# Reordering of the windowed-attention pipeline in `local_layers`: score, output-transpose and value-projection steps across the tensor, scalar and vector engines

A Trainium2 kernel in raw Bass, reviewed for correctness before it was run.

## The reference

~~~python
import numpy as np
import jax
import jax.numpy as jnp
def _softmax(x, axis=-1):
    return jax.nn.softmax(x, axis=axis)
def _gelu(x):
    return jax.nn.gelu(x, approximate=True)
def _silu(x):
    return jax.nn.silu(x)
def _sigmoid(x):
    return jax.nn.sigmoid(x)
def _layernorm(x, axis=-1, eps=1e-05):
    m = jnp.mean(x, axis=axis, keepdims=True)
    v = jnp.var(x, axis=axis, keepdims=True)
    return (x - m) / jnp.sqrt(v + eps)
def _scatter_add(tgt, idx, src, axis=0):
    return tgt.at[idx].add(src)
def _segment_sum(src, seg, n):
    return jax.ops.segment_sum(src, seg, n)
kernel_name = 'mk_seq_postln_d1_jaxref_r4_56b29e'
def setup_inputs(seed: int=0):
    np.random.seed(seed)
    _w = jnp.asarray
    def _L0_attn_setup():
        import jax, jax.numpy as jnp
        import numpy as np
        EMB = 256
        H = 16
        D = EMB // H
        EPS = 1e-05
        SM_SCALE = 1.0
        CAUSAL = True
        NEG = -1e+30
        def _layernorm(t, g, b):
            m = jnp.mean(t, axis=-1, keepdims=True)
            v = jnp.mean(jnp.square(t - m), axis=-1, keepdims=True)
            return (t - m) * jax.lax.rsqrt(v + EPS) * g + b
        key = jax.random.key(seed)
        ks = jax.random.split(key, 8)
        N, L = (2, 512)
        x = jax.random.normal(ks[0], (N, L, EMB), dtype=jnp.float32)
        mask = jnp.ones((N, L), dtype=jnp.int32)
        s = 0.02
        Wq = jax.random.normal(ks[1], (EMB, EMB), dtype=jnp.float32) * s
        Wk = jax.random.normal(ks[2], (EMB, EMB), dtype=jnp.float32) * s
        Wv = jax.random.normal(ks[3], (EMB, EMB), dtype=jnp.float32) * s
        Wo = jax.random.normal(ks[4], (EMB, EMB), dtype=jnp.float32) * s
        bo = jnp.zeros((EMB,), dtype=jnp.float32)
        gq = jnp.ones((D,), dtype=jnp.float32)
        bq = jnp.zeros((D,), dtype=jnp.float32)
        gk = jnp.ones((D,), dtype=jnp.float32)
        bk = jnp.zeros((D,), dtype=jnp.float32)
        return {'x': x, 'mask': mask, 'Wq': Wq, 'Wk': Wk, 'Wv': Wv, 'gq': gq, 'bq': bq, 'gk': gk, 'bk': bk, 'Wo': Wo, 'bo': bo}
    _L0_attn_in = _L0_attn_setup()
    def _L0_ffn_setup():
        import jax, jax.numpy as jnp
        import numpy as np
        DIM = 256
        DEPTH = 2
        HEADS = 8
        DIM_HEAD = 64
        WINDOW = 128
        INNER = HEADS * DIM_HEAD
        HID = int(DIM * 4 * 2 / 3)
        B, N = (2, 2048)
        QK_SCALE = 8.0
        def shift_token(t):
            t1, t2 = jnp.split(t, 2, axis=-1)
            t2 = jnp.pad(t2, ((0, 0), (1, 0), (0, 0)))[:, :-1]
            return jnp.concatenate([t1, t2], axis=-1)
        def l2norm(t):
            return t / jnp.clip(jnp.linalg.norm(t, axis=-1, keepdims=True), 1e-12)
        def rotate_half(x):
            x1, x2 = jnp.split(x, 2, axis=-1)
            return jnp.concatenate([-x2, x1], axis=-1)
        def rotary_xpos(q, k):
            n = q.shape[-2]
            half_idx = jnp.arange(0, DIM_HEAD, 2, dtype=jnp.float32)
            inv_freq = 1.0 / 10000.0 ** (half_idx / DIM_HEAD)
            t = jnp.arange(n, dtype=jnp.float32)
            freqs = t[:, None] * inv_freq[None, :]
            freqs = jnp.concatenate([freqs, freqs], axis=-1)
            base = (half_idx + 0.4 * DIM_HEAD) / (1.4 * DIM_HEAD)
            power = (t - n // 2) / float(WINDOW // 2)
            scale = base[None, :] ** power[:, None]
            scale = jnp.concatenate([scale, scale], axis=-1)
            cos, sin = (jnp.cos(freqs), jnp.sin(freqs))
            q = q * cos * scale + rotate_half(q) * sin * scale
            k = k * cos / scale + rotate_half(k) * sin / scale
            return (q, k)
        def local_attention(q, k, v):
            b, h, n, d = q.shape
            w = n // WINDOW
            bq = q.reshape(b, h, w, WINDOW, d) * QK_SCALE
            bk = k.reshape(b, h, w, WINDOW, d)
            bv = v.reshape(b, h, w, WINDOW, d)
            def look_around(t):
                p = jnp.pad(t, ((0, 0), (0, 0), (1, 0), (0, 0), (0, 0)))
                return jnp.concatenate([p[:, :, :w], p[:, :, 1:]], axis=3)
            bk, bv = (look_around(bk), look_around(bv))
            bt = jnp.arange(n).reshape(w, WINDOW)
            btp = jnp.pad(bt, ((1, 0), (0, 0)), constant_values=-1)
            btk = jnp.concatenate([btp[:w], btp[1:]], axis=1)
            sim = jnp.einsum('bhwid,bhwjd->bhwij', bq, bk)
            i = bt[:, :, None]
            j = btk[:, None, :]
            mask = (i < j) | (i > j + WINDOW) | (j == -1)
            sim = jnp.where(mask, -jnp.finfo(sim.dtype).max, sim)
            attn = jax.nn.softmax(sim, axis=-1)
            out = jnp.einsum('bhwij,bhwjd->bhwid', attn, bv)
            return out.reshape(b, h, n, d)
        def _layer(x, wqkv, qs, ksc, wo, lg, lb, w1, b1, w2, b2):
            b, n, _ = x.shape
            h = shift_token(x)
            qkv = h @ wqkv
            q, k, v = jnp.split(qkv, 3, axis=-1)
            to_heads = lambda t: t.reshape(b, n, HEADS, DIM_HEAD).transpose(0, 2, 1, 3)
            q, k, v = (to_heads(q), to_heads(k), to_heads(v))
            q = l2norm(q) * qs
            k = l2norm(k) * ksc
            q, k = rotary_xpos(q, k)
            o = local_attention(q, k, v)
            o = o.transpose(0, 2, 1, 3).reshape(b, n, INNER)
            x = x + o @ wo
            h = shift_token(x)
            mu = h.mean(-1, keepdims=True)
            var = h.var(-1, keepdims=True)
            h = (h - mu) / jnp.sqrt(var + 1e-05) * lg + lb
            h = h @ w1 + b1
            a, g = jnp.split(h, 2, axis=-1)
            h = a * jax.nn.gelu(g, approximate=False)
            x = x + h @ w2 + b2
            return x
        key = jax.random.key(seed)
        ks = jax.random.split(key, 6)
        return {'x': jax.random.normal(ks[0], (B, N, DIM), jnp.float32), 'wqkv': jax.random.normal(ks[1], (DEPTH, DIM, 3 * INNER), jnp.float32) * 0.02, 'q_scale': jnp.ones((DEPTH, DIM_HEAD), jnp.float32), 'k_scale': jnp.ones((DEPTH, DIM_HEAD), jnp.float32), 'wo': jax.random.normal(ks[2], (DEPTH, INNER, DIM), jnp.float32) * 0.02, 'ln_g': jnp.ones((DEPTH, DIM), jnp.float32), 'ln_b': jnp.zeros((DEPTH, DIM), jnp.float32), 'w1': jax.random.normal(ks[3], (DEPTH, DIM, 2 * HID), jnp.float32) * 0.02, 'b1': jnp.zeros((DEPTH, 2 * HID), jnp.float32), 'w2': jax.random.normal(ks[4], (DEPTH, HID, DIM), jnp.float32) * 0.02, 'b2': jnp.zeros((DEPTH, DIM), jnp.float32)}
    _L0_ffn_in = _L0_ffn_setup()
    _d = {'L0_attn_x': _L0_attn_in['x'], 'L0_attn_mask': _L0_attn_in['mask'], 'L0_attn_Wq': _L0_attn_in['Wq'], 'L0_attn_Wk': _L0_attn_in['Wk'], 'L0_attn_Wv': _L0_attn_in['Wv'], 'L0_attn_gq': _L0_attn_in['gq'], 'L0_attn_bq': _L0_attn_in['bq'], 'L0_attn_gk': _L0_attn_in['gk'], 'L0_attn_bk': _L0_attn_in['bk'], 'L0_attn_Wo': _L0_attn_in['Wo'], 'L0_attn_bo': _L0_attn_in['bo'], 'L0_ffn_wqkv': _L0_ffn_in['wqkv'], 'L0_ffn_q_scale': _L0_ffn_in['q_scale'], 'L0_ffn_k_scale': _L0_ffn_in['k_scale'], 'L0_ffn_wo': _L0_ffn_in['wo'], 'L0_ffn_ln_g': _L0_ffn_in['ln_g'], 'L0_ffn_ln_b': _L0_ffn_in['ln_b'], 'L0_ffn_w1': _L0_ffn_in['w1'], 'L0_ffn_b1': _L0_ffn_in['b1'], 'L0_ffn_w2': _L0_ffn_in['w2'], 'L0_ffn_b2': _L0_ffn_in['b2']}
    _x0 = _d['L0_attn_x']
    _d['L0_attn_x'] = jax.random.normal(jax.random.fold_in(jax.random.key(seed), 1), (8, 1024, 256), dtype=_x0.dtype)
    del _x0
    return _d
def reference(L0_attn_x, L0_attn_mask, L0_attn_Wq, L0_attn_Wk, L0_attn_Wv, L0_attn_gq, L0_attn_bq, L0_attn_gk, L0_attn_bk, L0_attn_Wo, L0_attn_bo, L0_ffn_wqkv, L0_ffn_q_scale, L0_ffn_k_scale, L0_ffn_wo, L0_ffn_ln_g, L0_ffn_ln_b, L0_ffn_w1, L0_ffn_b1, L0_ffn_w2, L0_ffn_b2):
    def _L0_attn_ref(x, mask, Wq, Wk, Wv, gq, bq, gk, bk, Wo, bo):
        import jax, jax.numpy as jnp
        import numpy as np
        EMB = 256
        H = 16
        D = EMB // H
        EPS = 1e-05
        SM_SCALE = 1.0
        CAUSAL = True
        NEG = -1e+30
        def _layernorm(t, g, b):
            m = jnp.mean(t, axis=-1, keepdims=True)
            v = jnp.mean(jnp.square(t - m), axis=-1, keepdims=True)
            return (t - m) * jax.lax.rsqrt(v + EPS) * g + b
        N, L, _ = x.shape
        q = (x @ Wq.T).reshape(N, L, H, D).transpose(0, 2, 1, 3)
        k = (x @ Wk.T).reshape(N, L, H, D).transpose(0, 2, 1, 3)
        v = (x @ Wv.T).reshape(N, L, H, D).transpose(0, 2, 1, 3)
        q = _layernorm(q, gq, bq)
        k = _layernorm(k, gk, bk)
        scores = jnp.einsum('nhld,nhmd->nhlm', q, k) * SM_SCALE
        if CAUSAL:
            causal = jnp.tril(jnp.ones((L, L), dtype=bool))
            scores = jnp.where(causal, scores, NEG)
        attn = jax.nn.softmax(scores, axis=-1)
        out = jnp.einsum('nhlm,nhmd->nhld', attn, v)
        out = out.transpose(0, 2, 1, 3).reshape(N, L, EMB)
        return out @ Wo.T + bo
    def _L0_ffn_ref(x, wqkv, q_scale, k_scale, wo, ln_g, ln_b, w1, b1, w2, b2):
        import jax, jax.numpy as jnp
        import numpy as np
        DIM = 256
        DEPTH = 2
        HEADS = 8
        DIM_HEAD = 64
        WINDOW = 128
        INNER = HEADS * DIM_HEAD
        HID = int(DIM * 4 * 2 / 3)
        B, N = (2, 2048)
        QK_SCALE = 8.0
        def shift_token(t):
            t1, t2 = jnp.split(t, 2, axis=-1)
            t2 = jnp.pad(t2, ((0, 0), (1, 0), (0, 0)))[:, :-1]
            return jnp.concatenate([t1, t2], axis=-1)
        def l2norm(t):
            return t / jnp.clip(jnp.linalg.norm(t, axis=-1, keepdims=True), 1e-12)
        def rotate_half(x):
            x1, x2 = jnp.split(x, 2, axis=-1)
            return jnp.concatenate([-x2, x1], axis=-1)
        def rotary_xpos(q, k):
            n = q.shape[-2]
            half_idx = jnp.arange(0, DIM_HEAD, 2, dtype=jnp.float32)
            inv_freq = 1.0 / 10000.0 ** (half_idx / DIM_HEAD)
            t = jnp.arange(n, dtype=jnp.float32)
            freqs = t[:, None] * inv_freq[None, :]
            freqs = jnp.concatenate([freqs, freqs], axis=-1)
            base = (half_idx + 0.4 * DIM_HEAD) / (1.4 * DIM_HEAD)
            power = (t - n // 2) / float(WINDOW // 2)
            scale = base[None, :] ** power[:, None]
            scale = jnp.concatenate([scale, scale], axis=-1)
            cos, sin = (jnp.cos(freqs), jnp.sin(freqs))
            q = q * cos * scale + rotate_half(q) * sin * scale
            k = k * cos / scale + rotate_half(k) * sin / scale
            return (q, k)
        def local_attention(q, k, v):
            b, h, n, d = q.shape
            w = n // WINDOW
            bq = q.reshape(b, h, w, WINDOW, d) * QK_SCALE
            bk = k.reshape(b, h, w, WINDOW, d)
            bv = v.reshape(b, h, w, WINDOW, d)
            def look_around(t):
                p = jnp.pad(t, ((0, 0), (0, 0), (1, 0), (0, 0), (0, 0)))
                return jnp.concatenate([p[:, :, :w], p[:, :, 1:]], axis=3)
            bk, bv = (look_around(bk), look_around(bv))
            bt = jnp.arange(n).reshape(w, WINDOW)
            btp = jnp.pad(bt, ((1, 0), (0, 0)), constant_values=-1)
            btk = jnp.concatenate([btp[:w], btp[1:]], axis=1)
            sim = jnp.einsum('bhwid,bhwjd->bhwij', bq, bk)
            i = bt[:, :, None]
            j = btk[:, None, :]
            mask = (i < j) | (i > j + WINDOW) | (j == -1)
            sim = jnp.where(mask, -jnp.finfo(sim.dtype).max, sim)
            attn = jax.nn.softmax(sim, axis=-1)
            out = jnp.einsum('bhwij,bhwjd->bhwid', attn, bv)
            return out.reshape(b, h, n, d)
        def _layer(x, wqkv, qs, ksc, wo, lg, lb, w1, b1, w2, b2):
            b, n, _ = x.shape
            h = shift_token(x)
            qkv = h @ wqkv
            q, k, v = jnp.split(qkv, 3, axis=-1)
            to_heads = lambda t: t.reshape(b, n, HEADS, DIM_HEAD).transpose(0, 2, 1, 3)
            q, k, v = (to_heads(q), to_heads(k), to_heads(v))
            q = l2norm(q) * qs
            k = l2norm(k) * ksc
            q, k = rotary_xpos(q, k)
            o = local_attention(q, k, v)
            o = o.transpose(0, 2, 1, 3).reshape(b, n, INNER)
            x = x + o @ wo
            h = shift_token(x)
            mu = h.mean(-1, keepdims=True)
            var = h.var(-1, keepdims=True)
            h = (h - mu) / jnp.sqrt(var + 1e-05) * lg + lb
            h = h @ w1 + b1
            a, g = jnp.split(h, 2, axis=-1)
            h = a * jax.nn.gelu(g, approximate=False)
            x = x + h @ w2 + b2
            return x
        for l in range(DEPTH):
            x = _layer(x, wqkv[l], q_scale[l], k_scale[l], wo[l], ln_g[l], ln_b[l], w1[l], b1[l], w2[l], b2[l])
        return x
    x = L0_attn_x
    x = _layernorm(x + _L0_attn_ref(x, L0_attn_mask, L0_attn_Wq, L0_attn_Wk, L0_attn_Wv, L0_attn_gq, L0_attn_bq, L0_attn_gk, L0_attn_bk, L0_attn_Wo, L0_attn_bo), axis=-1)
    x = _layernorm(x + _L0_ffn_ref(x, L0_ffn_wqkv, L0_ffn_q_scale, L0_ffn_k_scale, L0_ffn_wo, L0_ffn_ln_g, L0_ffn_ln_b, L0_ffn_w1, L0_ffn_b1, L0_ffn_w2, L0_ffn_b2), axis=-1)
    return x
_drawn_inputs = setup_inputs
def setup_inputs(seed=0):
    import zlib
    import numpy as np
    out = dict(_drawn_inputs(seed))
    spreads = {'L0_attn_gq': (1.0, 0.6),
     'L0_attn_bq': (0.0, 0.8),
     'L0_attn_gk': (1.0, 0.6),
     'L0_attn_bk': (0.0, 0.8),
     'L0_attn_bo': (0.0, 0.1),
     'L0_ffn_q_scale': (1.0, 0.6),
     'L0_ffn_k_scale': (1.0, 0.6),
     'L0_ffn_ln_g': (1.0, 0.6),
     'L0_ffn_ln_b': (0.0, 0.8),
     'L0_ffn_b1': (0.0, 0.8),
     'L0_ffn_b2': (0.0, 0.1)}
    factors = {'L0_ffn_wqkv': 3.032, 'L0_ffn_wo': 2.915}
    for name, (base, spread) in spreads.items():
        noise = np.random.default_rng([zlib.crc32(name.encode()), seed]).standard_normal(out[name].shape)
        drawn = base * np.exp(spread * noise) if base else spread * noise
        out[name] = jnp.asarray(drawn.astype(out[name].dtype))
    for name, factor in factors.items():
        out[name] = (out[name] * factor).astype(out[name].dtype)
    return out
~~~

## The kernel before

This version passed the check below.

Parts that the change does not touch are left out, as marked.

~~~python
from contextlib import ExitStack
import concourse.bass as bass
from concourse import mybir
F32 = mybir.dt.float32
F32R = mybir.dt.float32r
BF16 = mybir.dt.bfloat16
ALU = mybir.AluOpType
ACT = mybir.ActivationFunctionType
AX = mybir.AxisListType
P = 128
BANK = 512
EPS = 1e-5
LEAD = P
def wait_alone(eng, sem, value, spare):
    eng.wait_ge(sem, value)
    eng.sem_inc(spare, 1)
def causal_attention(nc, x, w_qkv, w_out, ln_g, ln_b, b_out, ident_in, mask_in, x_mid):
    B, L, E = x.shape
    TILES = L // P
    KC = E // P
    D = 16
    GROUPS = 4
    HG = 4
    GW = 3 * HG * D
    QW = HG * D
    CH = BANK // P
    CHUNKS = TILES // CH
    UNITS = CHUNKS * HG * CH
    BLOCKS = CHUNKS * HG
    TCH = sum(-(-(i + 1) // CH) for i in range(TILES)) * HG
    NT = 3
    assert TCH % NT == 0
    with ExitStack() as ctx:
        def sb(name, shape, dt):
            return ctx.enter_context(nc.sbuf_tensor(name, shape, dt))
        def ps(name, shape, dt=F32):
            return ctx.enter_context(nc.psum_tensor(name, shape, dt))
        def sem(name):
            return ctx.enter_context(nc.semaphore(name))
# ... lines 40 to 62 left out
        NP = 2
# ... lines 64 to 75 left out
        S = [ps(f"a_S{i}", [P, 2 * BANK]) for i in range(2)]
        T = [ps(f"a_T{i}", [P, BANK]) for i in range(NT)]
        O = ps("a_O", [P, BANK])
# ... lines 79 to 111 left out
        tlo_done = sem("a_tlo_done")
        pv_done = sem("a_pv_done")
        ohi_done = sem("a_ohi_done")
        olo_done = sem("a_olo_done")
# ... lines 116 to 187 left out
        def _(pe):
            pe.wait_ge(w_ready, 2 * KC + 4)
            with pe.Fori(0, B) as b:
# ... lines 191 to 198 left out
                with pe.Fori(0, GROUPS) as g:
# ... lines 200 to 258 left out
                    def mix(v):
# ... lines 260 to 263 left out
                        for kt in range((c + 1) * CH):
                            off = max(0, kt - c * CH) * P
                            for a in (pT_hi[:, v % 2], pT_lo):
                                mm = pe.matmul(O[:, off:BANK], v_st[:, kt, j * P:(j + 1) * P], a[:, kt, off:BANK],
                                               start=(j == 0 and kt == 0 and a is not pT_lo),
                                               stop=(j == HG - 1 and kt == (c + 1) * CH - 1 and a is pT_lo))
                        mm.then_inc(pv_done, 1)
                    for q in range(UNITS + 3):
                        if q < UNITS:
# ... lines 273 to 287 left out
        def _(act):
            act.nop().then_inc(exp_done, 1)
            with act.Fori(0, B) as b:
# ... lines 291 to 294 left out
                with act.Fori(0, GROUPS) as g:
# ... lines 296 to 328 left out
                    def turned(q):
                        c, j, ii = unit[q]
                        v = q // CH
                        if v >= 2 and ii == 0:
                            act.wait_ge(pv_done, n * BLOCKS + v - 1)
                        for z in range(first_tch[q], first_tch[q + 1]):
                            _, k0, k1 = tch[z]
# ... lines 336 to 339 left out
                    def taken(c):
                        act.wait_ge(pv_done, n * BLOCKS + (c + 1) * HG)
                        act.activation(oT_hi[:, bass.ds(g, 1), c * BANK:(c + 1) * BANK], O[:, :],
                                       ACT.Copy).then_inc(ohi_done, 1)
# ... lines 344 to 353 left out
        def _(dve):
# ... lines 355 to 381 left out
            LINKS = 4
            with dve.Fori(0, B) as b:
# ... lines 384 to 388 left out
                with dve.Fori(0, GROUPS) as g:
# ... lines 390 to 402 left out
                    M = 2 * TILES * HG
# ... lines 404 to 431 left out
                    for z in range(1, 8, 2):
                        s, p, c = z // 4, z // 2 % 2, z % 2
                        dve.wait_ge(pt_done, n * 8 + z + 1)
                        dve.tensor_copy((qT, kT)[s][:, p, c * BANK:(c + 1) * BANK], pR[z % 4][:, :]).then_inc(pt_dve, 1)
                    def maximum(q):
                        c, j, ii = unit[q]
                        w = (c * CH + ii + 1) * P
# ... lines 439 to 444 left out
                    def turned(q):
                        c, j, ii = unit[q]
                        v = q // CH
                        if ii == 0 and v >= 1:
                            dve.wait_ge(pv_done, n * BLOCKS + v)
                        for z in range(first_tch[q], first_tch[q + 1]):
                            _, k0, k1 = tch[z]
# ... lines 452 to 461 left out
                    for q in range(UNITS + 4):
                        if q < UNITS:
                            maximum(q)
                        if 1 <= q < UNITS + 1:
                            total(q - 1)
# ... lines 467 to 490 left out
def local_layers(nc, xs, B, out, rot, rot_scale, w_qkv, w_out, ident_in, mask_in, ln_gb, w1, b1, w2, b2):
    LAYERS = 2
    L, E = out.shape[1], out.shape[2]
    H, D = 8, 64
    W = H * D
    KC = E // P
    OC = W // P
    TILES = L // P
    U = 4
    TURNS = TILES // U
    assert TURNS == 2
    TL = B * TILES
    NQ = B * TURNS
    HH = H // 2
    HID = w1.shape[3] // 2
    FT = -(-HID // P)
    FR = [min(P, HID - f * P) for f in range(FT)]
    GT = 4
    NG = L // P // GT
    with ExitStack() as ctx:
        def keep(name, shape, dt):
            return ctx.enter_context(nc.sbuf_tensor(name, shape, dt))
        def ps(name, shape, dt=F32):
            return ctx.enter_context(nc.psum_tensor(name, shape, dt))
        def sem(name):
            return ctx.enter_context(nc.semaphore(name))
# ... lines 517 to 540 left out
        F = [ps(f"l_F{i}", [P, BANK]) for i in range(3)]
        S = ps("l_S", [P, HH, 2 * P])
        T = ps("l_T", [P, 2, BANK])
        O = ps("l_O", [P, BANK])
# ... lines 545 to 552 left out
        def sb(name, shape, dt):
            return place.enter_context(nc.sbuf_tensor(name, shape, dt))
# ... lines 555 to 603 left out
        pT_lo_ok = sem("l_pT_lo_ok")
        pv_done = sem("l_pv_done")
        osb_ok = sem("l_osb_ok")
        oT_done = sem("l_oT_done")
# ... lines 608 to 612 left out
        FZ = (F[0], F[1], F[2], F[1])
        FP = (F[1], F[2], F[0])
# ... lines 615 to 629 left out
        A = [F[0], T[:, 0, :]]
        G = [F[1], T[:, 1, :]]
        ZT = [S[:, :, :].rearrange("p h n -> p (h n)")[:, 0:BANK], S[:, :, :].rearrange("p h n -> p (h n)")[:, BANK:]]
        Y = [F[2], O]
# ... lines 634 to 653 left out
        ENGINES = 5
# ... lines 655 to 661 left out
        def _(sp):
# ... lines 663 to 665 left out
            with sp.Fori(0, LAYERS) as l:
                SPLITS = 2 * (2 * KC + KC + 2)
# ... lines 668 to 685 left out
                with sp.Fori(0, B) as b:
                    with sp.Fori(0, TURNS) as q:
                        m = (l * B + b) * TURNS + q
                        row = LEAD + b * (L + 1) + q * (U * P)
                        for u in range(U):
                            load(row + ((u + 1) * P if u < U - 1 else U * P + q), (u + 1) % U)
                            store(row + (u - 1) * P if u else row + q - (P + 1), U * m + l + u, u % 2)
                store(LEAD + B * (L + 1) - 1 - P, (l + 1) * TL + l, 0)
                wait_alone(sp, d_y[0], (l + 1) * (TL // 2 + 1) * 16 + 1, spare)
                wait_alone(sp, d_y[1], (l + 1) * (TL // 2) * 16 + 1, spare)
                meet(sp, 2 * l + 1)
                with sp.Fori(0, B) as b:
# ... lines 698 to 722 left out
        def _(pool):
# ... lines 724 to 731 left out
            with pool.Fori(0, LAYERS) as l:
                def front(f, tile, v):
# ... lines 734 to 751 left out
                    pool.tensor_tensor(rn[:, v, 0:H], ss[:, 1, 0:H], half[:, 0:H], ALU.pow).then_inc(rn_ok[0], 1)
                front(l * (TL + 1), slice(0, 1), 0)
                with pool.Fori(0, B) as b:
                    with pool.Fori(0, TURNS) as q:
# ... lines 756 to 780 left out
        def _(pe):
            pe.wait_ge(const_ok, 6 + 2)
            with pe.Fori(0, LAYERS) as l:
                wait_alone(pe, split, (l + 1) * 2 * (3 * KC + 2), spare)
                def turn_x(f, v, loads):
# ... lines 786 to 788 left out
                    pe.transpose(T[:, 1, P:2 * P], h2[:, v, :], ident[:, :]).then_inc(hT_done, 1)
                def project(f, s):
                    if s == 1:
                        pe.wait_ge(hT_lo_ok, f + 1)
# ... lines 793 to 813 left out
                    for h in range(HH):
                        tr = pe.transpose(FZ[z][:, h * P:(h + 1) * P],
                                          qd[:, s, hf * HH + h, :, :].rearrange("p a d -> p (a d)"), ident[:, :])
                    tr.then_inc(qkT_done, 1)
                def scores(t, f, hf, mk):
                    pe.wait_ge(st_lo_ok, 4 * f + 4 + hf)
                    if hf:
                        pe.wait_ge(exp_ok, 2 * t + 1)
                    for h in range(HH):
                        hh = hf * HH + h
                        for z, kk in enumerate((k_hi, k_lo)):
                            pe.matmul(S[:, h, :], q_st[:, hh, :], kk[:, hh].rearrange("p a n -> p (a n)"),
                                      start=(z == 0), stop=False)
                        mm = pe.matmul(S[:, h, :], ident_b[:, :], mk.rearrange("p o a n -> p (o a n)"),
                                       start=False, stop=True)
                    mm.then_inc(s_done, 1)
                def turn_p(t, hf):
                    pe.wait_ge(exp_ok, 2 * t + hf + 1)
                    for c in range(2):
                        for z in range(4):
                            h, s = 2 * c + z // 2, z % 2
                            tr = pe.transpose(T[:, c, z * P:(z + 1) * P], prob[:, hf * HH + h, s, :], ident[:, :])
                        tr.then_inc(pT_done, 1)
                def mix(t, f, hf):
                    if hf == 0:
                        pe.wait_ge(y_ok, f + 2)
                        pe.wait_ge(vlo_ok, f + 2)
                    pe.wait_ge(pT_lo_ok, 4 * t + 2 * hf + 2)
                    for h in range(HH):
                        hh = hf * HH + h
                        ops = [(a, v, s) for s in range(2) for a, v in ((pT_hi, v_hi), (pT_hi, v_lo), (pT_lo, v_hi))]
                        for z, (a, v, s) in enumerate(ops):
                            mm = pe.matmul(O[:, hh * D:(hh + 1) * D], a[:, hf, h, s, :], v[:, s, hh, :],
                                           start=(z == 0), stop=(z == len(ops) - 1))
                    mm.then_inc(pv_done, 1)
                def turn_o(t):
                    pe.wait_ge(osb_ok, t + 1)
                    for k in range(OC):
                        tr = pe.transpose(T[:, 0, k * P:(k + 1) * P],
                                          osb[:, 2 * k:2 * k + 2, :].rearrange("p a d -> p (a d)"), ident[:, :])
                    tr.then_inc(oT_done, 1)
                def project_out(c):
                    pe.wait_ge(oT_lo_ok, c + 1)
                    ops = [(a, w, k) for k in range(OC) for a, w in ((oT_hi, wo_hi), (oT_lo, wo_hi), (oT_hi, wo_lo))]
                    for z, (a, w, k) in enumerate(ops):
                        mm = pe.matmul(O[:, 0:E], a[:, k, :], w[:, k, :], start=(z == 0), stop=(z == len(ops) - 1))
                    mm.then_inc(wo_done, 1)
                f = l * (TL + 1)
                turn_x(f, 0, l * (NQ + 1) + 1)
                for s in (1, 0):
                    project(f, s)
                for z in range(4):
                    stack(f, z)
                project(f, 2)
                with pe.Fori(0, B) as b:
                    with pe.Fori(0, TURNS) as q:
                        m = (l * B + b) * TURNS + q
                        for u in range(U):
                            t, f = U * m + u, U * m + l + u
                            turn_x(f + 1, (u + 1) % U, m + 1 if u < U - 1 else m + l + 2)
                            turn_o(t)
                            scores(t, f, 0, mask_b[:, bass.ds(q, 1)] if u == 0 else
                                   mask_b[:, 1:2] if u % 2 == 0 else mask_b[:, 2:3])
                            project(f + 1, 1)
                            project(f + 1, 0)
                            project_out(f)
                            turn_p(t, 0)
                            scores(t, f, 1, mask_b[:, bass.ds(q, 1)] if u == 0 else
                                   mask_b[:, 1:2] if u % 2 == 0 else mask_b[:, 2:3])
                            stack(f + 1, 0)
                            stack(f + 1, 1)
                            mix(t, f, 0)
                            turn_p(t, 1)
                            stack(f + 1, 2)
                            stack(f + 1, 3)
                            project(f + 1, 2)
                            mix(t, f, 1)
                turn_o((l + 1) * TL)
                project_out((l + 1) * TL + l)
                meet(pe, 2 * l + 1)
                with pe.Fori(0, B) as b:
                    with pe.Fori(0, NG) as g:
                        m = (l * B + b) * NG + g
                        pe.wait_ge(z_ok, m + 1)
                        for k in range(KC):
                            for t in range(GT):
                                tr = pe.transpose(ZT[k][:, t * P:(t + 1) * P], mz[:, t, k * P:(k + 1) * P], ident[:, :])
                            tr.then_inc(zT_done, 1)
                        pe.wait_ge(zlo_ok, m + 1)
                        for f in range(FT):
                            r = FR[f]
                            if f >= 2:
                                pe.wait_ge(hid_ok, m * FT + f - 1)
                            for dst, off in ((A[f % 2], 0), (G[f % 2], HID)):
                                ops = [(w, a, k) for k in range(KC) for w, a in
                                       ((w1_hi, zT_hi), (w1_lo, zT_hi), (w1_hi, zT_lo))]
                                for z, (w, a, k) in enumerate(ops):
                                    mm = pe.matmul(dst[0:r, :], w[:, k, off + f * P:off + f * P + r], a[:, k, :],
                                                   start=(z == 0), stop=(z == len(ops) - 1))
                            mm.then_inc(ag_done, 1)
                        pe.wait_ge(hlo_ok, (m + 1) * FT)
                        for t in range(GT):
                            o = Y[t // 2][:, (t % 2) * E:(t % 2 + 1) * E]
                            ops = [(a, w, f) for f in range(FT) for a, w in
                                   ((hid_hi, w2_hi), (hid_lo, w2_hi), (hid_hi, w2_lo))]
                            for z, (a, w, f) in enumerate(ops):
                                mm = pe.matmul(o, a[0:FR[f], f, t * P:(t + 1) * P], w[0:FR[f], f, :],
                                               start=(z == 0), stop=(z == len(ops) - 1))
                            mm.then_inc(w2_done, 1)
                        pe.wait_ge(my_ok, (m + 1) * GT)
                meet(pe, 2 * l + 2)
        @block.scalar
        def _(act):
            with act.Fori(0, LAYERS) as l:
                def x_hi(f):
                    act.wait_ge(hT_done, f + 1)
                    act.activation(hT_hi[:, :, :].rearrange("p k n -> p (k n)"), T[:, 1, 0:2 * P],
                                   ACT.Copy).then_inc(hT_hi_ok, 1)
                def o_hi(c):
                    act.wait_ge(oT_done, c + 1)
                    act.activation(oT_hi[:, :, :].rearrange("p k n -> p (k n)"), T[:, 0, :],
                                   ACT.Copy).then_inc(oT_hi_ok, 1)
                def copy_k(f):
                    act.wait_ge(proj_done[1], f + 1)
                    act.activation(kc[:, :], FP[1][:, :], ACT.Copy).then_inc(kc_ok, 1)
                def second(f, s):
                    act.wait_ge((q_first, k_first)[s], f + 1)
                    act.activation(qd[:, s, :, 1, :], qd[:, s, :, 0, :], ACT.Copy).then_inc((qr_ok, kr_ok)[s], 1)
                def square(f, s):
                    if s:
                        act.wait_ge(proj_done[1], f + 1)
                    else:
                        act.wait_ge(q_terms, f + 1)
                    act.activation(sq[:, s * H:(s + 1) * H, :].rearrange("p h d -> p (h d)"), FP[s][:, :],
                                   ACT.Square).then_inc(sq_ok[s], 1)
                def expo(t, hf, v):
                    act.wait_ge(mx_ok, 2 * t + hf + 1)
                    for hh in range(hf * HH, (hf + 1) * HH):
                        e = act.activation(prob[:, hh].rearrange("p a n -> p (a n)"), S[:, hh % HH, :], ACT.Exp,
                                           bias=mx[:, 1, hh:hh + 1], scale=rn[:, v, hh:hh + 1],
                                           accum_out=mx[:, 2, hh:hh + 1])
                    e.then_inc(exp_ok, 1)
                def p_hi(t, hf):
                    for c in range(2):
                        act.wait_ge(pT_done, 4 * t + 2 * hf + c + 1)
                        act.activation(pT_hi[:, hf, 2 * c:2 * c + 2].rearrange("p h s n -> p (h s n)"),
                                       T[:, c, :], ACT.Copy).then_inc(pT_hi_ok, 1)
                def stack_hi(f, z, v):
                    s, hf = z // 2, z % 2
                    act.wait_ge(qkT_done, 4 * f + z + 1)
                    hs = slice(hf * HH, (hf + 1) * HH)
                    act.activation(q_st[:, hs, :] if s == 0 else k_hi[:, hs, v, :],
                                   FZ[z][:, :].rearrange("p (h n) -> p h n", h=HH), ACT.Copy).then_inc(st_hi_ok, 1)
                def values_hi(f, v):
                    act.wait_ge(proj_done[2], f + 1)
                    act.activation(v_hi[:, v].rearrange("p h d -> p (h d)"), F[0][:, :], ACT.Copy).then_inc(vhi_ok, 1)
                f = l * (TL + 1)
                x_hi(f)
                copy_k(f)
                for s in (1, 0):
                    square(f, s)
                for z in range(4):
                    if z % 2 == 0:
                        second(f, z // 2)
                    stack_hi(f, z, 0)
                values_hi(f, 0)
                with act.Fori(0, B) as b:
                    with act.Fori(0, TURNS) as q:
                        m = (l * B + b) * TURNS + q
                        for u in range(U):
                            t, f, v = U * m + u, U * m + l + u, (u + 1) % 2
                            x_hi(f + 1)
                            o_hi(f)
                            copy_k(f + 1)
                            expo(t, 0, u % 2)
                            square(f + 1, 1)
                            square(f + 1, 0)
                            second(f + 1, 0)
                            p_hi(t, 0)
                            stack_hi(f + 1, 0, v)
                            stack_hi(f + 1, 1, v)
                            expo(t, 1, u % 2)
                            second(f + 1, 1)
                            p_hi(t, 1)
                            stack_hi(f + 1, 2, v)
                            stack_hi(f + 1, 3, v)
                            act.wait_ge(pv_done, 2 * t + 2)
                            values_hi(f + 1, v)
                o_hi((l + 1) * TL + l)
                meet(act, 2 * l + 1)
                with act.Fori(0, B) as b:
                    with act.Fori(0, NG) as g:
                        m = (l * B + b) * NG + g
                        act.wait_ge(zT_ok, m * 2 + 2)
                        act.activation(zT_hi[:, :, :], zT[:, :, :], ACT.Copy).then_inc(zhi_ok, 1)
                        for f in range(FT):
                            r = FR[f]
                            act.wait_ge(ag_done, m * FT + f + 1)
                            act.activation(gel[0:r, f % 2, :], G[f % 2][0:r, :], ACT.Gelu,
                                           bias=b1_col[0:r, 1, f:f + 1]).then_inc(gel_ok, 1)
                            act.wait_ge(hid_ok, m * FT + f + 1)
                            act.activation(hid_hi[0:r, f, :], hid[0:r, f % 2, :], ACT.Copy).then_inc(hhi_ok, 1)
                        act.wait_ge(w2_done, (m + 1) * GT)
                meet(act, 2 * l + 2)
        @block.vector
        def _(dve):
            dve.wait_ge(d_c[0], 16)
            dve.tensor_copy(ident_b[:, :], ident[:, :]).then_inc(const_ok, 1)
            dve.wait_ge(d_c[1], 16)
            dve.tensor_copy(mask_b[:, :, :, :], mask_f[:, :, :, :]).then_inc(const_ok, 1)
            dve.wait_ge(d_c[2], 16)
            dve.wait_ge(const_ok, 8)
            for c in (y_ok, osb_ok, vlo_ok, st_lo_ok, d_y[0], d_y[1]):
                dve.nop().then_inc(c, 1)
            with dve.Fori(0, LAYERS) as l:
                SPLITS = 2 * (3 * KC + 2)
                for n in range(4):
                    dve.wait_ge(d_c[3 + n], 16 * (l + 1))
                dve.tensor_tensor(tab[:, :, :, :].rearrange("p t z d -> p t (z d)"),
                                  rot_sb[:, :, :, :].rearrange("p t z d -> p t (z d)"),
                                  rsc[:, :, :].rearrange("p z d -> p (z d)").unsqueeze(1).broadcast_to(
                                      [P, TILES, 4 * D]), ALU.mult)
                HW = 3 * W // 2
                dsts = ([(wq_hi[:, k, a * HW:(a + 1) * HW], wq_lo[:, k, a * HW:(a + 1) * HW])
                         for k in range(KC) for a in range(2)]
                        + [(w1_hi[:, k, :], w1_lo[:, k, :]) for k in range(KC)]
                        + [(wo_hi[:, :, :].rearrange("p a b -> p (a b)"), wo_lo[:, :, :].rearrange("p a b -> p (a b)")),
                           (w2_hi[:, :, :].rearrange("p a b -> p (a b)"), w2_lo[:, :, :].rearrange("p a b -> p (a b)"))])
                for n, (hi, lo) in enumerate(dsts):
                    dve.wait_ge(d_c[7], 16 * (l * len(dsts) + n + 1))
                    w = hi.shape[1]
                    dve.tensor_copy(hi, stage[:, 0:w]).then_inc(split, 1)
                    dve.wait_ge(split, l * SPLITS + 2 * n + 1)
                    dve.tensor_tensor(lo, stage[:, 0:w], hi.bitcast(F32), ALU.subtract).then_inc(split, 1)
                wait_alone(dve, split, (l + 1) * SPLITS, spare)
                def x_lo(f):
                    dve.wait_ge(hT_hi_ok, f + 1)
                    dve.tensor_tensor(hT_lo[:, :, :].rearrange("p k n -> p (k n)"), T[:, 1, 0:2 * P],
                                      hT_hi[:, :, :].rearrange("p k n -> p (k n)").bitcast(F32),
                                      ALU.subtract).then_inc(hT_lo_ok, 1)
                def o_lo(c):
                    dve.wait_ge(oT_hi_ok, c + 1)
                    dve.tensor_tensor(oT_lo[:, :, :].rearrange("p k n -> p (k n)"), T[:, 0, :],
                                      oT_hi[:, :, :].rearrange("p k n -> p (k n)").bitcast(F32),
                                      ALU.subtract).then_inc(oT_lo_ok, 1)
                def residual(c, v, w, stores):
                    dve.wait_ge(wo_done, c + 1)
                    dve.wait_ge(d_y[w], 16 * stores + 1)
# ... lines 1062 to 1064 left out
                    dve.wait_ge(sq_ok[s], f + 1)
                    dve.tensor_reduce(ss[:, 0, hs], sq[:, hs, :], AX.X, ALU.add).then_inc(sum_ok[s], 1)
                    dve.wait_ge(sum_ok[s], f + 1)
                    dve.tensor_scalar(ss[:, 1, hs], ss[:, 0, hs], 1e-24, None, ALU.max).then_inc(ss_ok[s], 1)
                def rotate_q(f, tile):
                    wait_alone(dve, proj_done[0], f + 1, spare)
                    q3 = F[1][:, :].rearrange("p (h d) -> p h d", h=H)
                    def row(z, a, c):
                        return tab[:, tile, z, a:c].broadcast_to([P, H, c - a])
                    dve.tensor_tensor(ta[:, 0], q3, row(0, 0, D), ALU.mult)
                    dve.tensor_tensor(tb[:, 0, :, 0:D // 2], q3[:, :, D // 2:D], row(1, 0, D // 2), ALU.mult)
                    dve.tensor_tensor(tb[:, 0, :, D // 2:D], q3[:, :, 0:D // 2], row(1, D // 2, D),
                                      ALU.mult).then_inc(q_terms, 1)
                    dve.wait_ge(q_terms, f + 1)
                    dve.tensor_tensor(qd[:, 0, :, 0, :], ta[:, 0], tb[:, 0], ALU.add).then_inc(q_first, 1)
                def stack_lo(f, z, v):
                    s, hf = z // 2, z % 2
                    dve.wait_ge(st_hi_ok, 4 * f + z + 1)
                    src = FZ[z][:, :].rearrange("p (h n) -> p h n", h=HH)
                    hs = slice(hf * HH, (hf + 1) * HH)
                    if s == 0:
                        dve.tensor_tensor(q_st[D:P, hs, :], src[D:P], q_st[D:P, hs, :].bitcast(F32),
                                          ALU.subtract).then_inc(st_lo_ok, 1)
                    else:
                        dve.tensor_tensor(k_lo[:, hs, v, :], src, k_hi[:, hs, v, :].bitcast(F32),
                                          ALU.subtract).then_inc(st_lo_ok, 1)
                def values_lo(f, v):
                    dve.wait_ge(vhi_ok, f + 1)
                    dve.tensor_tensor(v_lo[:, v].rearrange("p h d -> p (h d)"), F[0][:, :],
                                      v_hi[:, v].rearrange("p h d -> p (h d)").bitcast(F32),
                                      ALU.subtract).then_inc(vlo_ok, 1)
                def maximum(t, f, hf, v):
                    hs = slice(hf * HH, (hf + 1) * HH)
                    dve.wait_ge(s_done, 2 * t + hf + 1)
                    dve.tensor_reduce(mx[:, 0, hs], S[:, :, :], AX.X, ALU.max, negate=True).then_inc(m_ok, 1)
                    dve.wait_ge(rn_ok[0], f + 1)
                    dve.wait_ge(m_ok, 2 * t + hf + 1)
                    dve.tensor_tensor(mx[:, 1, hs], mx[:, 0, hs], rn[:, v, hs], ALU.mult).then_inc(mx_ok, 1)
                def p_lo(t, hf):
                    for c in range(2):
                        dve.wait_ge(pT_hi_ok, 4 * t + 2 * hf + c + 1)
                        dve.tensor_tensor(pT_lo[:, hf, 2 * c:2 * c + 2].rearrange("p h s n -> p (h s n)"), T[:, c, :],
                                          pT_hi[:, hf, 2 * c:2 * c + 2].rearrange("p h s n -> p (h s n)").bitcast(F32),
                                          ALU.subtract).then_inc(pT_lo_ok, 1)
                def normalise(t):
                    dve.wait_ge(exp_ok, 2 * t + 2)
                    dve.reciprocal(mx[:, 3, :], mx[:, 2, :]).then_inc(ri_ok, 1)
                    dve.wait_ge(ri_ok, t + 1)
                    dve.wait_ge(pv_done, 2 * t + 2)
                    dve.tensor_tensor(osb[:, :, :], O[:, :].rearrange("p (h d) -> p h d", h=H),
                                      mx[:, 3, :].unsqueeze(2).broadcast_to([P, H, D]), ALU.mult).then_inc(osb_ok, 1)
                f = l * (TL + 1)
                x_lo(f)
                rotate_q(f, slice(0, 1))
                for s in (1, 0):
                    norms(f, s)
                stack_lo(f, 0, 0)
                stack_lo(f, 1, 0)
                stack_lo(f, 2, 0)
                stack_lo(f, 3, 0)
                values_lo(f, 0)
                with dve.Fori(0, B) as b:
                    with dve.Fori(0, TURNS) as q:
                        m = (l * B + b) * TURNS + q
                        for u in range(U):
                            t, f, v = U * m + u, U * m + l + u, (u + 1) % 2
                            x_lo(f + 1)
                            o_lo(f)
                            maximum(t, f, 0, u % 2)
                            rotate_q(f + 1, next_tile(q, u))
                            residual(f, (u - 1) % U, u % 2, 2 * m + (u // 2) + (l if u % 2 == 0 else 0))
                            norms(f + 1, 1)
                            p_lo(t, 0)
                            maximum(t, f, 1, u % 2)
                            stack_lo(f + 1, 0, v)
                            stack_lo(f + 1, 1, v)
                            norms(f + 1, 0)
                            p_lo(t, 1)
                            stack_lo(f + 1, 2, v)
                            stack_lo(f + 1, 3, v)
                            normalise(t)
                            values_lo(f + 1, v)
                o_lo((l + 1) * TL + l)
                residual((l + 1) * TL + l, U - 1, 0, (l + 1) * TL // 2 + l)
                meet(dve, 2 * l + 1)
                with dve.Fori(0, B) as b:
                    with dve.Fori(0, NG) as g:
                        m = (l * B + b) * NG + g
                        dve.wait_ge(d_mx, 16 * (m + 1))
                        dve.wait_ge(d_mh, 16 * (m + 1))
                        for t in range(GT):
                            dve.bn_stats(mbn[:, t, 0, :], mxt[:, t, 0:P])
                            st = dve.bn_stats(mbn[:, t, 1, :], mh2[:, t, :])
                        st.then_inc(bn_ok, 1)
                        wait_alone(dve, bn_ok, 2 * m + 1, spare)
                        for t in range(GT):
                            st = dve.bn_aggr(mmv[:, t, :], mbn[:, t].rearrange("p a s -> p (a s)"))
                        st.then_inc(bn_ok, 1)
                        dve.wait_ge(bn_ok, 2 * m + 2)
                        dve.tensor_scalar(mrs[:, 0, :], mmv[:, :, 1], EPS, None, ALU.add).then_inc(ve_ok, 1)
                        dve.wait_ge(rs_ok, m + 1)
                        for t in range(GT):
                            dve.tensor_scalar(mz[:, t, 0:P], mxt[:, t, 0:P], mmv[:, t, 0:1], mrs[:, 1, t:t + 1],
                                              ALU.subtract, ALU.mult)
                            st = dve.tensor_scalar(mz[:, t, P:E], mh2[:, t, :], mmv[:, t, 0:1], mrs[:, 1, t:t + 1],
                                                   ALU.subtract, ALU.mult)
                        st.then_inc(z_ok, 1)
                        for k in range(KC):
                            dve.wait_ge(zT_done, 2 * m + k + 1)
                            dve.tensor_scalar(zT[:, k, :], ZT[k], gb_col[:, 0, k:k + 1], gb_col[:, 1, k:k + 1],
                                              ALU.mult, ALU.add).then_inc(zT_ok, 1)
                        dve.wait_ge(zhi_ok, m + 1)
                        dve.wait_ge(zT_ok, 2 * m + 2)
                        dve.tensor_tensor(zT_lo[:, :, :], zT[:, :, :], zT_hi[:, :, :].bitcast(F32),
                                          ALU.subtract).then_inc(zlo_ok, 1)
                        for f in range(FT):
                            r = FR[f]
                            dve.wait_ge(gel_ok, m * FT + f + 1)
                            if f >= 2:
                                dve.wait_ge(hlo_ok, m * FT + f - 1)
                            dve.scalar_tensor_tensor(hid[0:r, f % 2, :], A[f % 2][0:r, :], b1_col[0:r, 0, f:f + 1],
                                                     gel[0:r, f % 2, :], ALU.add, ALU.mult).then_inc(hid_ok, 1)
                        dve.wait_ge(xb_ok, m + 1)
                        for t in range(GT):
                            dve.wait_ge(w2_done, m * GT + (t | 1) + 1)
                            dve.tensor_tensor(my[:, t, :], Y[t // 2][:, (t % 2) * E:(t % 2 + 1) * E], mxt[:, t, :],
                                              ALU.add).then_inc(my_ok, 1)
                meet(dve, 2 * l + 2)
            with dve.Fori(0, B) as b:
                with dve.Fori(0, NG) as g:
                    m = b * NG + g
                    dve.wait_ge(d_fx, 16 * (m + 1))
                    dve.wait_ge(d_fy, 16 * (m + 1))
                    dve.tensor_tensor(mz[:, :, :], mz[:, :, :], mxt[:, :, :], ALU.add).then_inc(f_add, 1)
                    dve.wait_ge(f_add, m + 1)
                    for t in range(GT):
                        st = dve.bn_stats(mbn[:, t, 0, :], mz[:, t, :])
                    st.then_inc(f_bn, 1)
                    wait_alone(dve, f_bn, 2 * m + 1, spare)
                    for t in range(GT):
                        st = dve.bn_aggr(mmv[:, t, :], mbn[:, t, 0, :])
                    st.then_inc(f_bn, 1)
# ... lines 1207 to 1212 left out
def build(nc, h, out):
    B, L, E = h["x"].shape
    xs = nc.dram_tensor("states", (3, LEAD + B * (L + 1) + P + 1, E), F32, kind="Internal").ap()
# ... lines 1216 to 1276 left out
def kernel(**inputs):
# ... lines 1278 to 1283 left out
    h = {k: nc.dram_tensor(k, t.shape, F32, kind="ExternalInput").ap() for k, t in a.items()}
    B, L, E = a["x"].shape
    out = nc.dram_tensor("out", (B, L, E), F32, kind="ExternalOutput").ap()
# ... lines 1287 to 1290 left out
~~~

## The change

The change shortens the critical path of each attention tile. The tensor engine issues the first half's scores before the output transpose, so the row maximum can start sooner, and it projects the next tile's values between the two halves of the mix. The scalar and vector engines evacuate a tile's values at the start of the trip that uses them, not at the end of the trip before. One last evacuation after the loop keeps the counts as they were, and the scalar engine no longer has to wait for the mix.

~~~diff
--- before.py
+++ after.py
@@ -870,11 +870,11 @@
                         m = (l * B + b) * TURNS + q
                         for u in range(U):
                             t, f = U * m + u, U * m + l + u
                             turn_x(f + 1, (u + 1) % U, m + 1 if u < U - 1 else m + l + 2)
-                            turn_o(t)
                             scores(t, f, 0, mask_b[:, bass.ds(q, 1)] if u == 0 else
                                    mask_b[:, 1:2] if u % 2 == 0 else mask_b[:, 2:3])
+                            turn_o(t)
                             project(f + 1, 1)
                             project(f + 1, 0)
                             project_out(f)
                             turn_p(t, 0)
@@ -882,12 +882,12 @@
                                    mask_b[:, 1:2] if u % 2 == 0 else mask_b[:, 2:3])
                             stack(f + 1, 0)
                             stack(f + 1, 1)
                             mix(t, f, 0)
+                            project(f + 1, 2)
                             turn_p(t, 1)
                             stack(f + 1, 2)
                             stack(f + 1, 3)
-                            project(f + 1, 2)
                             mix(t, f, 1)
                 turn_o((l + 1) * TL)
                 project_out((l + 1) * TL + l)
                 meet(pe, 2 * l + 1)
@@ -975,15 +975,15 @@
                 for z in range(4):
                     if z % 2 == 0:
                         second(f, z // 2)
                     stack_hi(f, z, 0)
-                values_hi(f, 0)
                 with act.Fori(0, B) as b:
                     with act.Fori(0, TURNS) as q:
                         m = (l * B + b) * TURNS + q
                         for u in range(U):
                             t, f, v = U * m + u, U * m + l + u, (u + 1) % 2
                             x_hi(f + 1)
+                            values_hi(f, u % 2)
                             o_hi(f)
                             copy_k(f + 1)
                             expo(t, 0, u % 2)
                             square(f + 1, 1)
@@ -996,10 +996,9 @@
                             second(f + 1, 1)
                             p_hi(t, 1)
                             stack_hi(f + 1, 2, v)
                             stack_hi(f + 1, 3, v)
-                            act.wait_ge(pv_done, 2 * t + 2)
-                            values_hi(f + 1, v)
+                values_hi((l + 1) * TL + l, 0)
                 o_hi((l + 1) * TL + l)
                 meet(act, 2 * l + 1)
                 with act.Fori(0, B) as b:
                     with act.Fori(0, NG) as g:
@@ -1121,17 +1120,17 @@
                 stack_lo(f, 0, 0)
                 stack_lo(f, 1, 0)
                 stack_lo(f, 2, 0)
                 stack_lo(f, 3, 0)
-                values_lo(f, 0)
                 with dve.Fori(0, B) as b:
                     with dve.Fori(0, TURNS) as q:
                         m = (l * B + b) * TURNS + q
                         for u in range(U):
                             t, f, v = U * m + u, U * m + l + u, (u + 1) % 2
                             x_lo(f + 1)
+                            values_lo(f, u % 2)
+                            maximum(t, f, 0, u % 2)
                             o_lo(f)
-                            maximum(t, f, 0, u % 2)
                             rotate_q(f + 1, next_tile(q, u))
                             residual(f, (u - 1) % U, u % 2, 2 * m + (u // 2) + (l if u % 2 == 0 else 0))
                             norms(f + 1, 1)
                             p_lo(t, 0)
@@ -1142,9 +1141,9 @@
                             p_lo(t, 1)
                             stack_lo(f + 1, 2, v)
                             stack_lo(f + 1, 3, v)
                             normalise(t)
-                            values_lo(f + 1, v)
+                values_lo((l + 1) * TL + l, 0)
                 o_lo((l + 1) * TL + l)
                 residual((l + 1) * TL + l, U - 1, 0, (l + 1) * TL // 2 + l)
                 meet(dve, 2 * l + 1)
                 with dve.Fori(0, B) as b:
~~~

## The check

The check is the build for the chip, then a run in the instruction-level simulator with its race detector on. The run must end, and the outputs must be finite and agree with the reference within bounds. The ways it can end:

A. it passes
B. a data race: two accesses to the same memory (SBUF, PSUM or DRAM) that nothing orders, a PSUM bank conflict among them
C. a semaphore race: a wait that different increments can meet, or an increment or clear that is not ordered with a wait and can change what the wait sees
D. deadlock or hang: instructions wait on each other for ever, whether the build finds the cycle, the simulator stops, or the run times out
E. NaN or inf turns up in an output or on the way
F. wrong values: finite, but they differ from the reference by more than the check allows
G. a read of memory that was never written or still holds another tile's data, or an access out of bounds
H. the build refuses the kernel: no space, an operand or instruction that the hardware rules do not allow, or a check of the builder such as low-precision accumulation
I. the chip stops the program with an error

## The review, before the run

**Value buffers `v_hi`, `v_lo` (highest risk).** `mix(t, f, hf)` reads both slots (`v[:, s, hh, :]`, s = 0 and 1). At trip u, slot u%2 holds tile f and the other slot holds f-1. Evacuating tile f+1 overwrites f-1, so it must follow `mix(t, f, 1)`. The old code had `act.wait_ge(pv_done, 2 * t + 2)` for this, and that line is gone.

- Inside the loop another edge replaces it. `values_hi(f, u % 2)` follows `x_hi(f + 1)`, which waits `hT_done >= f + 2`. That comes from `turn_x(f + 1)`, which PE issues after `mix(t-1, f-1, 1)`. This is safe.
- After the loop no `x_hi` precedes `values_hi((l + 1) * TL + l, 0)`. Its only wait is `proj_done[2] >= (l+1)*TL + l + 1`. PE meets that in the last trip at `project(f + 1, 2)`, which stands before `mix(t, f, 1)`.
- The scalar instruction before it is `stack_hi(f + 1, 3, v)`. Its wait on `qkT_done` is met by `stack(f + 1, 3)`, which also precedes `mix(t, f, 1)`. `o_hi`, whose `oT_done` would supply the order, comes one line later.
- At the last trip u = 3, so slot 0 holds tile f-1 and the tail writes slot 0. `mix(t, f, 1)` reads `v_hi[:, 0, 4..7, :]` there while the scalar engine writes all eight heads. No semaphore orders the two.
- The accesses should also overlap in time. The mix starts once `p_lo(t, 1)` is done. The write starts after two 512-column `stack_hi` copies, while 24 matmuls are issuing.
- `v_lo` is safe in the tail. `normalise(t)` precedes it on the vector engine and waits `pv_done >= 2t + 2`.

**F[0].** `stack(f+1, 0)` overwrites values f. `project_out(f)` waits `oT_lo_ok`, and `o_lo(f)` now follows `values_lo(f)`, so this is ordered. `project(f+1, 2)` now precedes `stack(f+1, 3)` and needs `stack_lo(f+1, 0)` done, that is `st_lo_ok >= 4(f+1)+2`. Part of `project`'s waits is not shown. If it leaned on `stack(f, 3)`, this would be a second race. If it asked for all four stacks, it would deadlock. A wait for exactly the first stack is satisfiable, because `stack_lo(f+1, 0)` needs only earlier PE work.

**T banks.** `turn_o` writes `T[:, 0]` after the previous mix waited `pT_lo_ok >= 4(t-1)+4`. `turn_p(t, 0)` follows `project` and `project_out`, which wait `hT_lo_ok` and `oT_lo_ok`. Safe.

**S.** `scores(t, f, 0)` follows `turn_p(t-1, 1)`, which waited `exp_ok`. Moving it ahead of `turn_o` loses nothing. Safe.

**O.** `project_out` still follows `turn_o`, which waits `osb_ok >= t + 1`. Mix still waits `y_ok >= f + 2`. Safe.

**hT, q_st, k_hi, k_lo.** `project(f, 2)` still precedes `turn_x(f+1)`, and the stacks still follow `scores(t, f, 1)`. Safe.

**Counts.** Values run TL times in the loop plus once after it, TL+1 per layer as before. `vlo_ok` starts at 1 and reaches f+2 after tile f, which is what mix asks. Slot parity matches: the old (u+1)%2 is the next trip's u%2, and the last is 0.

**Deadlock over visible waits.** `values_lo(f)` needs `project(f, 2)` from the previous trip. `maximum(t, f, 0)` needs scores, which PE reaches with `st_lo_ok` already met. `o_lo` needs `turn_o`, which follows those scores. No cycle.

**Numerics, shapes and space.** Operands and allocations are unchanged. The tail race could also spoil the last tile of each layer, but a race detector should report it first.

Least trust: the scalar engine's `values_hi((l + 1) * TL + l, 0)` after the loop.

Chances: A 5%, B 87%, C 1%, D 3%, E 0.5%, F 2%, G 0.5%, H 0.5%, I 0.5%.

Forecast: B

## The result

The version failed with a data race.

~~~text
RaceCondition: Single-core race (core 0)
READ(l_v_hi) without proper synchronization with prior op WRITE(l_v_hi) which is Activation instruction #4979, but this READ is only synchronized with Activation instructions through #4976.
Prior Instruction I-4504 : ACT Activation wait:S[l_v_done]>=R[Activation_tmp_4501] out=[dt.float32r@l_v_hi_set:[[1024, 128], [1, 512]]] in=[dt.float32@l_F0_set:[[512, 128], [1, 512]], 0, 1, 0] func=ActivationFunctionType.Copy  update:S[l_vhi_ok]++1
Current Instruction I-3870 :  PE Matmult wait:S[l_pT_lo_ok]>=R[PE_tmp_3867] out=[dt.float32@l_O_set+256:[[512, 128], [1, 64]]] in=[dt.float32r@l_v_hi_set+256:[[1024, 128], [1, 64]], dt.float32r@l_pT_hi_set+1024:[[2048, 128], [1, 128]]] start_tensor_calc=True stop_tensor_calc=False tile_size=(128, 128) tile_position=(0, 0) 
~~~

## The repair

A later version passed the same check. Against the failing version:

~~~diff
--- before.py
+++ after.py
@@ -991,20 +991,20 @@
                             second(f + 1, 0)
                             p_hi(t, 0)
                             stack_hi(f + 1, 0, v)
                             stack_hi(f + 1, 1, v)
                             expo(t, 1, u % 2)
                             second(f + 1, 1)
                             p_hi(t, 1)
                             stack_hi(f + 1, 2, v)
                             stack_hi(f + 1, 3, v)
+                o_hi((l + 1) * TL + l)
                 values_hi((l + 1) * TL + l, 0)
-                o_hi((l + 1) * TL + l)
                 meet(act, 2 * l + 1)
                 with act.Fori(0, B) as b:
                     with act.Fori(0, NG) as g:
                         m = (l * B + b) * NG + g
                         act.wait_ge(zT_ok, m * 2 + 2)
                         act.activation(zT_hi[:, :, :], zT[:, :, :], ACT.Copy).then_inc(zhi_ok, 1)
                         for f in range(FT):
                             r = FR[f]
                             act.wait_ge(ag_done, m * FT + f + 1)
~~~

## Why

**The fault.** In the scalar engine's program, `values_hi((l + 1) * TL + l, 0)` stands directly after the loop, before `o_hi((l + 1) * TL + l)`. It overwrites slot 0 of `v_hi` while the tensor engine's last `mix(t, f, 1)` may still need that slot. The removed line `act.wait_ge(pv_done, 2 * t + 2)` used to forbid this.

**What slot 0 holds.** The last trip has u = 3, q = TURNS - 1 and b = B - 1, so f = (l+1)·TL + l - 1. Values of tile f sit in slot u % 2 = 1, and slot 0 holds tile f-1. `mix` reads both slots through `for s in range(2)`. The tail writes tile f+1 into slot 0.

**What orders the tail write.** Its own wait is on the value projection, which `project(f + 1, 2)` meets. The scalar instruction before it is `stack_hi(f + 1, 3, v)`, whose wait is met by `stack(f + 1, 3)`. Both tensor-engine steps come before `mix(t, f, 1)` in code order, so neither shows that the mix has finished.

**Matching the report.**

- The writer has `l_v_hi_set` at offset 0 with 512 elements, and it increments `l_vhi_ok`. That is `values_hi` into slot 0.
- The reader takes `l_v_hi_set+256`, which is slot 0, head 4 (4 × 64). Its output is `l_O_set+256`, again head 4. Its other operand is `l_pT_hi_set+1024`, which is hf = 1, h = 0, s = 0. With `start_tensor_calc=True`, it is the first matmul of a `mix(..., 1)`.
- That matmul waits on `l_pT_lo_ok`. The chain runs back through `p_lo(t, 1)` to the second copy of `p_hi(t, 1)`. After that copy the scalar engine issues `stack_hi(f + 1, 2, v)`, `stack_hi(f + 1, 3, v)` and the tail `values_hi`. That is three instructions, the distance from #4976 to #4979.
- A `values_hi` inside the loop would stand four after, because `x_hi(f + 1)` comes between. It is also ordered: `x_hi(f + 1)` waits `hT_done`, from a `turn_x` issued after the previous trip's second mix.

**The repair.** It swaps the two tail lines. `o_hi((l + 1) * TL + l)` waits for `oT_done` to reach (l+1)(TL+1). That count needs the tail `turn_o((l + 1) * TL)`, which the tensor engine issues after the last `mix(t, f, 1)`. `turn_o` also waits `osb_ok`, which `normalise(t)` raises only after `pv_done >= 2t + 2`. The scalar engine runs in order, so `values_hi` now follows every read of the old slot.

This cures the race; it does not merely quiet the check. It adds no cycle: `normalise(t)` stands before the tail `values_lo` on the vector engine, so `turn_o` does not depend on the tail `values_hi`.

**What has nothing to do with it.** The repair keeps every other reordered line and passes, among them the scores ahead of `turn_o`, the earlier `project(f + 1, 2)`, and the in-loop `values_hi` and `values_lo`. Before the change, `project(f + 1, 2)` already stood ahead of `mix(t, f, 1)`, so its move did not remove the order. Dropping the wait and placing the tail copy before `o_hi` did.

**Not settled.** How far the values would have been off is not run.

## On a chip

It could do harm on a chip: the Trainium skill's architecture overview says that engines run in parallel and that unsynchronised concurrent access to the same memory is a real hazard. By the code, the last tile of a layer could then mix its upper four heads with tile f+1's `v_hi` where tile f-1's belongs, giving finite but wrong outputs. This is not run on a chip.

## The review in hindsight

The review was right in both letter and place. The deciding step was to treat the run after the loop separately from the trips inside it. It found that inside the loop "`values_hi(f, u % 2)` follows `x_hi(f + 1)`", which replaces the lost wait, and that "After the loop no `x_hi` precedes" the last copy. It then checked the nearest waits ahead of the write, `proj_done[2]` and `qkT_done`, against the tensor engine's order and saw both met before `mix(t, f, 1)`. It even observed that `o_hi`, "one line later", would supply the order, and that swap is the repair.

One detail was a guess. The review placed the write "while 24 matmuls are issuing", but the report has the write prior to the first of them. That suggests that in the simulator the write came ahead of the second half's mix and not during it, but the message gives no times. The letter does not depend on this.

## What to carry to other kernels

When a wait is deleted because another instruction's wait, ahead of the guarded write on the same engine, already implies it, find that instruction ahead of the write at every place where the write occurs, including the prologue and the copy left after the loop. A step moved from the end of one trip to the start of the next gains those of the next trip's waits that stand ahead of it, but its last instance after the loop has only the waits that stand ahead of it there. For a two-slot buffer, name which tile the slot holds at that point, who reads it last, and which semaphore proves that read finished.
